# A change to a kernel

A Trainium2 kernel in raw Bass. Each change is traced through the code before it is run; then its result is given, and at the end why.

## The inputs

From the reference program:

~~~python
kernel_name = 'mk_seq_preln_d1_jaxref_r4_ec02d0'
~~~

The reference program's inputs, by name, type and shape:

~~~text
L0_attn_x: float32 [8, 1024, 256]
L0_attn_w_qkv: float32 [768, 256]
L0_attn_w_out: float32 [256, 256]
L0_attn_b_out: float32 [256]
L0_ffn_norm1_w: float32 [256]
L0_ffn_norm2_w: float32 [256]
L0_ffn_Wq: float32 [256, 256]
L0_ffn_Wdkv: float32 [128, 256]
L0_ffn_Wuk: float32 [256, 128]
L0_ffn_Wuv: float32 [256, 128]
L0_ffn_Wo: float32 [256, 256]
L0_ffn_ln_g: float32 [128]
L0_ffn_ln_b: float32 [128]
L0_ffn_gate_w: float32 [4, 256]
L0_ffn_gate_b: float32 [4]
L0_ffn_W1: float32 [4, 1024, 256]
L0_ffn_b1: float32 [4, 1024]
L0_ffn_W2: float32 [4, 256, 1024]
L0_ffn_b2: float32 [4, 256]
~~~

## The kernel

This version passes the check below. Parts that the changes do not touch are left out, as marked.

~~~python
from contextlib import ExitStack
import concourse.bass as bass
from concourse import mybir
P = 128
D = 256
HEADS, HD = 16, 16
LAT = 128
EXPERTS, HID = 4, 1024
B, T = 8, 1024
TT = T // P
DC = D // P
HC = HID // P
HALF = 512
GROUP = 4
GROUPS = HEADS // GROUP
VC = P // GROUP
PARTS = 3
TERMS = [(0, 0), (1, 0), (2, 0), (0, 1), (1, 1), (0, 2)]
STACK = len(TERMS) * HD
SCALE = 1.0 / 4.0
MASKED = -1e30
SLOTS = 3
UNROLL = 17
TILES = -(-(B * TT + EXPERTS - 1) // UNROLL) * UNROLL
GATHERED = 4
# ... lines 26 to 29 left out
ALU = mybir.AluOpType
ACT = mybir.ActivationFunctionType
AX_X = mybir.AxisListType.X
ROOT_GUESS = 0x5F3759DF
STEPS = []
# ... lines 35 to 38 left out
NSTEP = len(STEPS)
NALL = GROUPS * NSTEP
SCORE_SLOTS = [1 if w <= HALF // 2 else 2 for _, _, _, w in STEPS]
UNITS = [("q", 0), ("k", 0), ("q", 1), ("k", 1)]
def closes(s):
    i = s % NSTEP
    return i == NSTEP - 1 or STEPS[i + 1][0] != STEPS[i][0]
def project_first(q):
    items = [(0, ("getx", q)), (0, ("table", 0, q)), (9, ("stat", 0, 0, q)), (10, ("stat", 0, 1, q)), (10, ("root", 0, q)),
             (11, ("norm", 0, 0, q)), (12, ("norm", 0, 1, q)), (13, ("turn", "xt0", 0, q)),
             (14, ("turn", "xt0", 1, q))]
    for u in range(len(UNITS)):
        at = (20, 23, 33, 39)[u]
        items += [(at, ("proj", 0, u, q)), (at + 1, ("split", 0, u, 0, 0, q)), (at + 1, ("swap", 0, u, q)),
                  (at + 1, ("sine", 0, u, q)), (at + 2, ("split", 0, u, 0, 1, q)), (at + 2, ("cosine", 0, u, q)),
                  (at + 2, ("split", 0, u, 1, 0, q)), (at + 3, ("parts", 0, u, 0, q)), (at + 3, ("split", 0, u, 1, 1, q)),
                  (at + 4, ("parts", 0, u, 1, q))]
    items += [(36, ("v", 0, 0, q)), (37, ("v", 0, 1, q))]
    return sorted(items, key=lambda x: x[0])
# ... lines 58 to 65 left out
    for at, u in ((26, 0), (30, 1), (33, 2), (36, 3)):
# ... lines 67 to 70 left out
def finish(q):
    return [(2, ("turn", "yt1", 0, q)), (3, ("turn", "yt1", 1, q)), (3, ("op", 1, 0, q)), (5, ("op", 1, 1, q)),
            (5, ("stat", 2, 0, q)), (6, ("stat", 2, 1, q)), (6, ("root", 2, q)),
            (7, ("norm", 2, 0, q)), (7, ("norm", 2, 1, q)), (8, ("sum", q)), (8, ("turn", "xt2", 0, q)),
            (9, ("turn", "xt2", 1, q)), (10, ("gate", q)), (11, ("pick", q)), (12, ("rows", q))]
LARGE = ()
def spread(own, others):
    items, done = [], 0
    for n, item in enumerate(own):
        upto = (n + 1) * len(others) // len(own)
        now = others[done:upto]
        if now and now[0][0] in LARGE:
            items.append(("begin", now[0]))
        items += [item] + now
        done = upto
    return items
# ... lines 87 to 114 left out
def maxima(g, q, at):
    blocks = ([(j, qb) for j in range(0, GROUP, 2) for qb in range(TT // 2)]
              + [(j, qb) for j in range(GROUP) for qb in range(TT // 2, TT)])
    return ([(at + n // 4, ("max", 1, g, j, qb, q)) for n, (j, qb) in enumerate(blocks)]
            + [(at + 5, ("mx", 1, g, q)), (at + 5, ("maxrow", g, q))])
def merged(*lists):
    return sorted((x for items in lists for x in items), key=lambda x: x[0])
def second_attention(q, others):
    beside = [(0, ("group", 1, 1, q)), (NSTEP, ("group", 1, 2, q)), (2 * NSTEP, ("group", 1, 3, q))]
    for g in range(1, GROUPS):
        beside += maxima(g, q, NSTEP * (g - 1) + 2)
    return attention(1, q, merged(beside, others))
def items_of_start():
    alone = lambda part: [x for _, x in part]
    values = [(0, ("v", 0, 0, 1)), (0, ("v", 0, 1, 1))]
    groups = [(0, ("group", 0, 1, 0)), (NSTEP, ("group", 0, 2, 0)), (2 * NSTEP, ("group", 0, 3, 0))]
    return (alone(project_first(0)) + [("group", 0, 0, 0)]
            + attention(0, 0, merged(groups, [x for x in project_first(1) if x[1][0] != "v"]))
            + alone(values) + [("group", 0, 0, 1)])
def items_of_loop():
    groups = [(0, ("group", 0, 1, 1)), (NSTEP, ("group", 0, 2, 1)), (2 * NSTEP, ("group", 0, 3, 1)),
              (3 * NSTEP, ("group", 1, 0, 0))]
    return (attention(0, 1, merged(finish(-1), project_second(0), groups, maxima(0, 0, 3 * NSTEP + 3)))
            + second_attention(0, merged(project_first(2), [(3 * NSTEP, ("group", 0, 0, 2))])))
def items_of_end():
    alone = lambda part: [x for _, x in part]
    return (alone(merged(finish(-1), project_second(0))) + [("group", 1, 0, 0)] + alone(maxima(0, 0, 0))
            + second_attention(0, []) + alone(finish(0)))
class Plan:
    USE_SLOT = ("turn", "proj", "swap", "v", "num", "den", "max", "op", "lat", "gate")
    def __init__(self, items):
        self.items = items
        self.first_of = {}
        def number(test):
            return {x: n for n, x in enumerate(x for x in items if test(x))}
# ... lines 150 to 165 left out
        self.table = number(lambda x: x[0] == "table")
        self.rows = number(lambda x: x[0] == "rows")
        self.at = {x: n for n, x in enumerate(items)}
        self.stacked, self.maxed, count, mcount = {}, {}, [0, 0], [0, 0]
        for x in items:
            if x[0] == "group":
                count[x[2] % 2] += 18 if x[1] == 0 else 9
                self.stacked[x[1:]] = count[x[2] % 2]
            if x[0] == "maxrow":
                mcount[x[1] % 2] += 1
                self.maxed[x[1:]] = mcount[x[1] % 2]
        self.stack_total, self.max_total = count, mcount
    def job_of(self, a, u, rotated, q):
        return self.job.get(("split", a, u, rotated, 1, q))
    def last_before(self, kind_test, item):
        n = self.at[item]
        found = [x for x in self.items[:n] if kind_test(x)]
        return found[-1] if found else None
def build(nc, x, wqkv, wout, bout, norms, wq, wdkv, wuk, wuv, wo, lnp, gate, gate_b, w1, b1, w2, b2,
          cos, sin, perm, ident_f, ident_b, mask_b, before, starts, tile_ids, token_ids, no_token, zero_row, zeros, out):
    rows = nc.dram_tensor("rows", ((B + 1) * T + 1, 2 * D), F32, kind="Internal").ap()
    chosen = nc.dram_tensor("chosen", (B + 1, P, TT, EXPERTS), F32, kind="Internal").ap()
    build_sequences(nc, x, wqkv, wout, bout, norms, wq, wdkv, wuk, wuv, wo, lnp, gate, gate_b,
                    cos, sin, perm, ident_f, ident_b, mask_b, zeros, rows, chosen)
    build_experts(nc, rows, chosen, norms, w1, b1, w2, b2, ident_f, before, starts, tile_ids, token_ids, no_token,
                  zero_row, out)
def build_sequences(nc, x, wqkv, wout, bout, norms, wq, wdkv, wuk, wuv, wo, lnp, gate, gate_b,
                    cos, sin, perm, ident_f, ident_b, mask_b, zeros, rows, chosen):
    scratch = nc.dram_tensor("head_parts", (6, HEADS, PARTS, HD, T), BF16, kind="Internal").ap()
    max_scratch = nc.dram_tensor("max_parts", (2, PARTS, GROUP, T), BF16, kind="Internal").ap()
    with ExitStack() as ctx:
        def sb(name, shape, dt=F32):
            return ctx.enter_context(nc.sbuf_tensor(name, shape, dt))
        def sem(name):
            return ctx.enter_context(nc.semaphore(name))
        slots = [ctx.enter_context(nc.psum_tensor(f"slot{i}", [P, 2 * HALF], F32)) for i in range(SLOTS)]
        o_bank = ctx.enter_context(nc.psum_tensor("o_bank", [P, HALF], F32))
        t_bank = ctx.enter_context(nc.psum_tensor("t_bank", [P, HALF], F32))
        wqkv_sb = sb("wqkv_sb", [P, DC, 3 * D])
        wout_sb = sb("wout_sb", [P, DC, D])
        wq_sb = sb("wq_sb", [P, DC, D])
        wdkv_sb = sb("wdkv_sb", [P, DC, LAT])
        wuk_sb = sb("wuk_sb", [P, D])
        wuv_sb = sb("wuv_sb", [P, D])
        wo_sb = sb("wo_sb", [P, DC, D])
        gate_sb = sb("gate_sb", [P, DC, EXPERTS])
        bout_sb = sb("bout_sb", [P, D])
        gate_b_sb = sb("gate_b_sb", [P, EXPERTS])
        norms_sb = sb("norms_sb", [P, 2, DC])
        ln_sb = sb("ln_sb", [P, 2])
        perm_sb = sb("perm_sb", [P, 2, P])
        idf = sb("idf", [P, P])
        idb = sb("idb", [P, P], BF16)
        mask_sb = sb("mask_sb", [P, 2, P], BF16)
        table_sb = sb("table_sb", [P, 2, T])
        xs = sb("xs", [P, TT, D])
        y0 = sb("y0", [P, TT, D])
        xn = sb("xn", [P, TT, D])
        zs = sb("zs", [P, TT, D])
        xt = sb("xt", [P, DC, T])
        tmp = sb("tmp", [P, 4 * T])
# ... lines 227 to 242 left out
        t8 = sb("t8", [P, 6, TT])
        xn_flat = xn[:].rearrange("p t d -> p (t d)")
        latn, latt = xn_flat[:, 0:T], xn_flat[:, T:2 * T]
        maxes = sb("maxes", [P, GROUP * TT])
# ... lines 247 to 250 left out
        onehot = sb("onehot", [P, TT, EXPERTS])
        s_const = sem("s_const")
        values_padded = sem("values_padded")
        ones_written = sem("ones_written")
        slot_filled = [sem(f"slot_filled{i}") for i in range(SLOTS)]
        slot_drained = [sem(f"slot_drained{i}") for i in range(SLOTS)]
# ... lines 257 to 261 left out
        bias_added = sem("bias_added")
        cos_done = sem("cos_done")
        rot_done = sem("rot_done")
        split_done = sem("split_done")
        onehot_ready = sem("onehot_ready")
        parts_out = [sem(f"parts_out{i}") for i in range(2)]
        stack_in = [sem(f"stack_in{i}") for i in range(2)]
        pv_done = sem("pv_done")
        o_drained = sem("o_drained")
        t_filled = sem("t_filled")
        t_drained = sem("t_drained")
        max_split = sem("max_split")
        max_out = sem("max_out")
        max_in = [sem(f"max_in{i}") for i in range(2)]
        rows_out = sem("rows_out")
        in_loop = ([v_step, x_landed, residual_landed, table_landed, normed, bias_added,
                    cos_done, rot_done, split_done, onehot_ready, pv_done, o_drained, t_filled, t_drained,
                    max_split, max_out, rows_out] + slot_filled + slot_drained + parts_out + stack_in + max_in)
        consts = [(wqkv_sb, wqkv), (wout_sb, wout), (wq_sb, wq), (wdkv_sb, wdkv), (wuk_sb, wuk), (wuv_sb, wuv),
                  (wo_sb, wo), (gate_sb, gate), (bout_sb, bout), (gate_b_sb, gate_b), (norms_sb, norms),
                  (ln_sb, lnp), (perm_sb, perm), (idf, ident_f), (idb, ident_b), (mask_sb, mask_b),
                  (xs, zeros), (xn, zeros), (zs, zeros)]
        with nc.Block(no_gpsimd_drain=True) as block:
            @block.sync
            def _(sp):
                for dst, src in consts:
                    sp.dma_start(dst[:], src).then_inc(s_const, 16)
                sp.wait_ge(s_const, 16 * len(consts))
            @block.vector
            def _(dve):
                for a in range(2):
                    nc.vector.memset(vs[a][:, :, :, HD:HD + 1], 1.0).then_inc(values_padded, 1)
                nc.vector.memset(o_bank[:], 0.0).then_inc(values_padded, 1)
                dve.wait_ge(values_padded, 3)
            @block.gpsimd
            def _(pool):
                for par in range(2):
                    nc.gpsimd.memset(turned[STACK:STACK + PARTS, par, 1, :], 1.0).then_inc(ones_written, 1)
                pool.wait_ge(ones_written, 2)
        def run(items, b, starts=False):
            plan = Plan(items)
            xin = xs if starts else x_plain
            def filled(eng, key):
                n = plan.slot[key]
                eng.wait_ge(slot_filled[n % SLOTS], n // SLOTS + 1)
                return slots[n % SLOTS]
            def wait_drained(eng, key):
                n = plan.slot[key]
                eng.wait_ge(slot_drained[n % SLOTS], n // SLOTS + 1)
            def drained(key):
                return slot_drained[plan.slot[key] % SLOTS]
            def wait_normed(eng, which, q):
                eng.wait_ge(normed, plan.normed[("norm", which, 1, q)] + 1)
            def x_of(q):
                return x[bass.ds(b + q, 1)].rearrange("b (t p) d -> p (b t) d", p=P)
            def unit_before(n):
                return next(k for k, m in plan.unit.items() if m == n - 2)
            with nc.Block(no_gpsimd_drain=True) as block:
                @block.sync
                def _(sp):
                    def load_stack(dst, row, g, side, par):
                        h0 = GROUP * g
                        at = 0
                        for term in ([[0, 1, 2], [0, 1], [0]] if side == 0 else [[0], [0], [0], [1], [1], [2]]):
                            n = len(term) * HD
                            src = scratch[row, h0:h0 + GROUP, term[0]:term[-1] + 1].rearrange("h t d n -> (t d) h n")
                            sp.dma_start(dst[at:at + n, :].rearrange("p (h n) -> p h n", h=GROUP),
                                         src).then_inc(stack_in[par], 16)
                            at += n
                    out_count = [0, 0]
                    for item in items:
# ... lines 333 to 341 left out
                        elif kind == "residual":
                            if plan.last_before(lambda k: k[0] == "rows", item):
                                sp.wait_ge(rows_out, 48)
                            sp.dma_start(xs[:], x_of(q)).then_inc(residual_landed, 16)
                        elif kind == "table":
                            prior = plan.last_before(lambda k: k[0] == "cosine", item)
                            if prior:
                                sp.wait_ge(rot_done, plan.cosine[prior] + 1)
                            sp.dma_start(table_sb[:, 0, :], cos[item[1]]).then_inc(table_landed, 16)
                            sp.dma_start(table_sb[:, 1, :], sin[item[1]]).then_inc(table_landed, 16)
                        elif kind == "parts":
                            a, u, rotated = item[1:4]
                            tensor, blk = UNITS[u]
                            job = plan.job_of(a, u, rotated, q)
                            row = 4 * a + 2 * rotated * (1 - a) + (tensor == "k")
                            sp.wait_ge(split_done, job + 1)
                            for g in range(GROUPS):
                                last = plan.last_before(lambda k: k[0] == "group" and k[1:3] == (a, g), item)
                                if last and last[3] != q:
                                    sp.wait_ge(stack_in[g % 2], 16 * plan.stacked[last[1:]])
                            for t in range(PARTS):
                                sp.dma_start(scratch[row, 8 * blk:8 * blk + 8, t],
                                             parts[:, job % 2, t, :]).then_inc(parts_out[job % 2], 16)
                            out_count[job % 2] += 16 * PARTS
                        elif kind == "group":
                            a, g = item[1:3]
                            par = g % 2
                            prior = plan.last_before(lambda k: k[0] == "pv" and k[2] // NSTEP % 2 == par
                                                     and k[2] % NSTEP == NSTEP - 2, item)
                            if prior:
                                sp.wait_ge(pv_done, plan.pv[prior] + 1)
                            for i in range(2):
                                if out_count[i]:
                                    sp.wait_ge(parts_out[i], out_count[i])
                            if a == 0:
                                turn = plan.last_before(lambda k: k[0] == "turn" and k[1] == "xt0", item)
                                if turn and par == 0:
                                    filled(sp, turn)
                                for side in range(2):
                                    load_stack(plain[:, par, side], side, g, side, par)
                            for side in range(2):
                                load_stack(turned[:, par, side], 2 + 2 * a + side, g, side, par)
                        elif kind == "maxrow":
                            g = item[1]
                            par = g % 2
                            n = plan.mx[("mx", 1, g, q)]
                            sp.wait_ge(max_split, n + 1)
                            for t in range(PARTS):
                                sp.dma_start(max_scratch[par, t].rearrange("j (r n) -> (j r) n", n=P),
                                             mpart[:, t, :]).then_inc(max_out, 16)
                            sp.wait_ge(max_out, 16 * PARTS * (n + 1))
                            sp.dma_start(turned[STACK:STACK + PARTS, par, 0, :].rearrange("p (h n) -> p h n", h=GROUP),
                                         max_scratch[par]).then_inc(max_in[par], 16)
                        elif kind == "rows":
                            rows_q = rows[0:(B + 1) * T].rearrange("(b t p) c -> b p t c", b=B + 1, p=P)
                            rows_q = rows_q[bass.ds(b + q + 1, 1)].rearrange("b p t c -> (b p) t c")
                            wait_normed(sp, 2, q)
                            sp.dma_start(rows_q[:, :, 0:D], xn[:]).then_inc(rows_out, 16)
                            sp.wait_ge(onehot_ready, plan.pick[("pick", q)] + 1)
                            sp.dma_start(chosen[bass.ds(b + q + 1, 1)].rearrange("b p t e -> (b p) t e"),
                                         onehot[:]).then_inc(rows_out, 16)
                            sp.dma_start(rows_q[:, :, D:2 * D], xs[:]).then_inc(rows_out, 16)
                    for i in range(2):
                        if out_count[i]:
                            sp.wait_ge(parts_out[i], out_count[i])
                        if plan.stack_total[i]:
                            sp.wait_ge(stack_in[i], 16 * plan.stack_total[i])
                        if plan.max_total[i]:
                            sp.wait_ge(max_in[i], 16 * plan.max_total[i])
                    if plan.rows:
                        sp.wait_ge(rows_out, 48 * len(plan.rows))
                    if plan.getx:
                        sp.wait_ge(x_landed, 16 * len(plan.getx))
                    if plan.residual:
                        sp.wait_ge(residual_landed, 16 * len(plan.residual))
                    if plan.table:
                        sp.wait_ge(table_landed, 32 * len(plan.table))
                @block.tensor
                def _(pe):
                    def take(key):
                        n = plan.slot[key]
                        if n >= SLOTS:
                            pe.wait_ge(slot_drained[n % SLOTS], n // SLOTS)
                        return slots[n % SLOTS]
                    def give(key, ins):
                        ins.then_inc(slot_filled[plan.slot[key] % SLOTS], 1)
                    def part_of(key, part, n):
                        if key not in plan.begun:
                            return range(n)
                        return range(n // 2) if part == 0 else range(n // 2, n)
                    def turn(key, part):
                        what, c, q = key[1:]
                        if what == "xt0":
                            wait_normed(pe, 0, q)
                            src = lambda t: xin[:, t, c * P:(c + 1) * P]
                        elif what == "yt0":
                            src = lambda t: y0[:, t, c * P:(c + 1) * P]
                        elif what == "lt":
                            wait_normed(pe, 3, q)
                            src = lambda t: latn[:, t * P:(t + 1) * P]
                        else:
                            if what == "xt1":
# ... lines 444 to 446 left out
                            else:
                                last_ot = plan.last_before(lambda k: k[0] == "ot" and k[1] == 1, key)
                                if last_ot:
                                    pe.wait_ge(t_drained, plan.bank[last_ot] + 1)
                            src = lambda t: xn[:, t, c * P:(c + 1) * P]
                        slot = take(key)
                        for t in part_of(key, part, TT):
                            last = nc.tensor.transpose(slot[:, t * P:(t + 1) * P], src(t), idf[:])
                        if part:
                            give(key, last)
                    def project(key, part):
                        a, u, q = key[1:]
                        tensor, blk = UNITS[u]
                        if a == 1 and tensor == "k":
                            wait_drained(pe, ("turn", "lt", 0, q))
                        else:
# ... lines 463 to 465 left out
                        for half in part_of(key, part, 2):
                            cols = slice(half * HALF, (half + 1) * HALF)
                            if a == 1 and tensor == "k":
                                pairs = [(wuk_sb[:, blk * P:(blk + 1) * P], latt[:, cols])]
                            elif a == 1:
                                pairs = [(wq_sb[:, c, blk * P:(blk + 1) * P], xt[:, c, cols]) for c in range(DC)]
                            else:
                                at = (tensor == "k") * D + blk * P
                                pairs = [(wqkv_sb[:, c, at:at + P], xt[:, c, cols]) for c in range(DC)]
                            for c, (w, r) in enumerate(pairs):
# ... lines 476 to 478 left out
                    def swap(key):
                        a, u, q = key[1:]
                        wait_drained(pe, ("proj", a, u, q))
                        slot = take(key)
                        for half in range(2):
                            cols = slice(half * HALF, (half + 1) * HALF)
                            last = nc.tensor.matmul(slot[:, cols], perm_sb[:, a, :], qs[plan.swap[key] % 2][:, cols],
                                                    start=True, stop=True)
                        give(key, last)
                    def token_rows(key, part, l, w, width):
                        slot = take(key)
                        per = 2 * HALF // width
                        first = per * key[-2] if isinstance(key[-2], int) else 0
                        for i in part_of(key, part, per):
                            n = len(w)
                            for c in range(n):
                                last = nc.tensor.matmul(slot[:, i * width:(i + 1) * width], l(c, first + i), w[c],
                                                        start=c == 0, stop=c == n - 1)
                        if part:
                            give(key, last)
                    def channels(c, t):
                        return xt[:, c, t * P:(t + 1) * P]
                    def head(buf, par, side, j, rows_):
                        return buf[0:rows_, par, side, j * T:(j + 1) * T]
                    for item in items:
# ... lines 504 to 619 left out
                        elif kind == "mx":
                            wait_drained(pe, ("max", 1, item[2], GROUP - 1, TT - 1, q))
                            if plan.bank[item] >= 1:
                                pe.wait_ge(t_drained, plan.bank[item])
                            nc.tensor.transpose(t_bank[0:GROUP * TT, 0:P], maxes[:, :], idf[:]).then_inc(t_filled, 1)
                @block.scalar
                def _(act):
                    for item in items:
                        kind, q = item[0], item[-1]
                        if starts and kind in ("turn", "proj", "v"):
                            continue
                        if kind == "turn" and item[1] == "xt0":
                            slot = filled(act, item)
                            nc.scalar.activation(xt[:, item[2], :], slot[:], ACT.Copy).then_inc(drained(item), 1)
                        elif kind == "proj" and item[1] == 0:
                            n = plan.unit[item]
                            if n >= 2:
                                _, a2, u2, q2 = unit_before(n)
                                filled(act, ("swap", a2, u2, q2))
                                act.wait_ge(cos_done, n - 1)
                                if a2 == 0:
                                    act.wait_ge(split_done, plan.job_of(0, u2, 0, q2) + 1)
                            slot = filled(act, item)
                            nc.scalar.activation(qs[n % 2], slot[:], ACT.Copy).then_inc(drained(item), 1)
                        elif kind == "v" and item[1] == 0:
                            h = item[2]
                            slot = filled(act, item)
                            nc.scalar.activation(vs[0][:, 4 * h:4 * h + 4, :, 0:HD],
                                                 slot[:].rearrange("p (t h d) -> p t h d", t=4, h=HEADS),
                                                 ACT.Copy).then_inc(drained(item), 1)
                        elif kind == "num":
                            s, part = item[2:4]
                            heads = GROUP // SCORE_SLOTS[s % NSTEP]
                            w = STEPS[s % NSTEP][3]
                            n = plan.pv[("pv", item[1], s, q)]
                            if part == 0 and n >= 2:
                                act.wait_ge(pv_done, n - 1)
                            slot = filled(act, item)
                            dst = prob[:, n % 2, heads * part * HALF:heads * (part + 1) * HALF]
                            nc.scalar.activation(dst.rearrange("p (h n) -> p h n", h=heads)[:, :, 0:w],
                                                 slot[:].rearrange("p (h n) -> p h n", h=heads)[:, :, 0:w],
                                                 ACT.Exp, scale=SCALE).then_inc(drained(item), 1)
                        elif kind == "den":
                            g, j, qb = item[2:5]
                            slot = filled(act, item)
                            h = GROUP * g + j
                            nc.scalar.activation(slot[:], slot[:], ACT.Exp, scale=SCALE,
                                                 accum_out=sums[:, qb, h:h + 1]).then_inc(drained(item), 1)
                        elif kind == "pv" and closes(item[2]) and item[1] == 1:
                            n = plan.half[item]
                            act.wait_ge(pv_done, plan.pv[item] + 1)
                            if n >= 2:
                                last = plan.last_before(lambda k: k[0] == "ot", item)
                                before = plan.last_before(lambda k: k[0] == "ot", last) or last
                                act.wait_ge(t_filled, plan.bank[before] + 1)
                            nc.scalar.activation(o_sb[:, n % 2, :], o_bank[:], ACT.Copy).then_inc(o_drained, 1)
                @block.gpsimd
                def _(pool):
                    for item in items:
                        kind, q = item[0], item[-1]
                        if kind == "residual":
                            pool.wait_ge(residual_landed, 16 * (plan.residual[item] + 1))
                            nc.gpsimd.tensor_tensor(xs[:], xs[:], bout_sb[:].unsqueeze(1).to_broadcast([P, TT, D]),
                                                    ALU.add).then_inc(bias_added, 1)
                        elif kind == "proj":
                            n = plan.unit[item]
                            wait_drained(pool, item)
                            tables = plan.last_before(lambda k: k[0] == "table", item)
                            pool.wait_ge(table_landed, 32 * (plan.table[tables] + 1))
                            if n >= 1:
                                pool.wait_ge(rot_done, n)
                            nc.gpsimd.tensor_tensor(cosq, qs[n % 2], table_sb[:, 0, :], ALU.mult).then_inc(cos_done, 1)
                @block.vector
                def _(dve):
                    steps = [0]
                    def link(ins):
                        steps[0] += 1
                        ins.then_inc(v_step, 1)
                        dve.wait_ge(v_step, steps[0])
                    def token_stats(which, part, q):
                        if which == 0 and part == 0:
                            dve.wait_ge(x_landed, 16 * (plan.getx[("getx", q)] + 1))
                        src = {0: lambda t: xin[:, t, :], 1: lambda t: xs[:, t, :], 2: lambda t: zs[:, t, :],
                               3: lambda t: latn[:, t * P:(t + 1) * P]}[which]
                        for t in range(4 * part, 4 * part + 4):
                            ins = nc.vector.bn_stats(stats[:, t, :], src(t))
                        link(ins)
                        for t in range(4 * part, 4 * part + 4):
                            ins = nc.vector.bn_aggr(mv[:, t, :], stats[:, t, :])
                        link(ins)
# ... lines 710 to 911 left out
def build_experts(nc, rows, chosen, norms, w1, b1, w2, b2, ident_f, before, starts, tile_ids, token_ids, no_token,
                  zero_row, out):
    table = nc.dram_tensor("token_of_slot", (P * TILES, 1), U32, kind="Internal").ap()
    out_rows = out.rearrange("b t d -> (b t) d")
    NT = B * TT
    with ExitStack() as ctx:
        def sb(name, shape, dt=F32):
            return ctx.enter_context(nc.sbuf_tensor(name, shape, dt))
        def sem(name):
            return ctx.enter_context(nc.semaphore(name))
        def pb(name, shape):
            return ctx.enter_context(nc.psum_tensor(name, shape, F32))
# ... lines 924 to 931 left out
        norms_sb = sb("norms2_sb", [P, 2, DC])
        idf = sb("idf2", [P, P])
# ... lines 934 to 960 left out
        s_const = sem("s_const2")
# ... lines 962 to 981 left out
        consts = [(norms_sb, norms), (idf, ident_f), (before_sb, before), (starts_sb, starts),
                  (tile_ids_sb, tile_ids), (token_ids_sb, token_ids)]
        with nc.Block() as block:
            @block.sync
            def _(sp):
                for dst, src in consts:
                    sp.dma_start(dst[:], src).then_inc(s_const, 16)
                sp.dma_start(oh[:].rearrange("p (b t) e -> p b t e", b=B),
                             chosen[1:].rearrange("b p t e -> p b t e")).then_inc(s_const, 16)
                sp.dma_start(table.rearrange("(p t) o -> p (t o)", p=P), no_token).then_inc(table_cleared, 16)
                sp.dma_start(rows[(B + 1) * T:], zero_row).then_inc(table_cleared, 16)
                for e in range(EXPERTS):
                    sp.dma_start(w1_sb[:, e], w1[e]).then_inc(w_landed, 16)
                    sp.dma_start(w2_sb[:, e], w2[e]).then_inc(w_landed, 16)
                sp.dma_start(b1_sb[:], b1).then_inc(w_landed, 16)
                sp.dma_start(b2_sb[:], b2).then_inc(w_landed, 16)
                sp.wait_ge(scattered, 16 * NT)
                sp.dma_start(tokens[:], table.rearrange("(p t) o -> p (t o)", p=P)).then_inc(tokens_in, 16)
                sp.wait_ge(tokens_in, 16)
            @block.tensor
            def _(pe):
                pe.wait_ge(s_const, 16 * (len(consts) + 1))
                oh_flat = oh[:].rearrange("p t e -> p (t e)")
                nc.tensor.matmul(h_ps[:, 0:NT * EXPERTS], before_sb[:, 0, :], oh_flat, start=True, stop=True)
                nc.tensor.matmul(h_ps[:, HALF:HALF + NT * EXPERTS], before_sb[:, 1, :], oh_flat,
                                 start=True, stop=True).then_inc(ranked, 1)
            @block.vector
            def _(dve):
                steps = [0]
                def link(ins):
                    steps[0] += 1
                    ins.then_inc(d_step, 1)
                    dve.wait_ge(d_step, steps[0])
                dve.wait_ge(ranked, 1)
                rank = h_ps[:, 0:NT * EXPERTS].rearrange("p (t e) -> p t e", e=EXPERTS)
                total = h_ps[:, HALF:HALF + NT * EXPERTS].rearrange("p (t e) -> p t e", e=EXPERTS)
                a, z = upto
                link(nc.vector.tensor_copy(a[:], total))
                n = 1
                while n < NT:
                    nc.vector.tensor_copy(z[:, 0:n, :], a[:, 0:n, :])
                    link(nc.vector.tensor_tensor(z[:, n:, :], a[:, n:, :], a[:, 0:NT - n, :], ALU.add))
                    a, z = z, a
                    n *= 2
                link(nc.vector.tensor_tensor(passed[:], starts_sb[:].unsqueeze(1).to_broadcast([P, EXPERTS, NT]),
                                             a[:, NT - 1, :].unsqueeze(2).to_broadcast([P, EXPERTS, NT]), ALU.is_lt))
                link(nc.vector.reduce_sum(tiles[:], passed[:], AX_X))
                link(nc.vector.tensor_copy(ends[:], tiles[:]))
                for e in range(1, EXPERTS):
                    link(nc.vector.tensor_tensor(ends[:, e:e + 1], ends[:, e - 1:e], tiles[:, e:e + 1], ALU.add))
                link(nc.vector.tensor_tensor(first[:], ends[:], tiles[:], ALU.subtract))
                link(nc.vector.tensor_scalar(first[:], first[:], float(P), None, ALU.mult))
                link(nc.vector.tensor_tensor(slot_of[:], total, a[:], ALU.subtract))
                link(nc.vector.tensor_tensor(slot_of[:], rank, slot_of[:], ALU.subtract))
                link(nc.vector.tensor_tensor(slot_of[:], slot_of[:], first[:].unsqueeze(1).to_broadcast([P, NT, EXPERTS]),
                                             ALU.add))
                link(nc.vector.tensor_tensor(slot_of[:], slot_of[:], oh[:], ALU.mult))
                link(nc.vector.reduce_sum(slot_f[:], slot_of[:], AX_X))
                link(nc.vector.tensor_copy(slot_i[:], slot_f[:]))
                link(nc.vector.tensor_scalar(slot_lo[:], slot_i[:], P - 1, None, ALU.bitwise_and))
                link(nc.vector.tensor_scalar(slot_hi[:], slot_i[:], P.bit_length() - 1, None, ALU.logical_shift_right))
                nc.vector.scalar_tensor_tensor(out=place[:], in0=slot_lo[:], scalar=float(TILES), in1=slot_hi[:],
                                               op0=ALU.mult, op1=ALU.add).then_inc(placed, 1)
                link(nc.vector.tensor_scalar(tile_expert_f[:], tile_ids_sb[:], ends[:, 0:1], None, ALU.is_ge))
                for e in range(1, EXPERTS - 1):
                    link(nc.vector.scalar_tensor_tensor(out=tile_expert_f[:], in0=tile_ids_sb[:], scalar=ends[:, e:e + 1],
                                                        in1=tile_expert_f[:], op0=ALU.is_ge, op1=ALU.add))
                nc.vector.tensor_copy(tile_expert[:], tile_expert_f[:]).then_inc(experts_ready, 1)
                dve.wait_ge(experts_ready, 1)
                dve.wait_ge(tokens_in, 16)
                link(nc.vector.tensor_scalar(out_tokens[:], tokens[:], -float(T), None, ALU.add))
            @block.gpsimd
            def _(pool):
                pool.wait_ge(placed, 1)
                pool.wait_ge(table_cleared, 32)
                for t in range(NT):
                    pool.indirect_dma_start(table, bass.IndirectOffsetOnAxis(ap=place[:, t:t + 1], axis=0),
                                            token_ids_sb[:, t:t + 1], None).then_inc(scattered, 16)
        in_loop = ([now_ready, x_turned, x_drained, h_made, h_drained, h_turned, ht_drained, y_made, y_based, y_added])
        def over_rounds(r, i, n):
            return r * (16 * len(range(i, UNROLL, GATHERED))) + 16 * n
        with nc.Fori(0, TILES // UNROLL, 1) as r:
            with nc.Block() as block:
                @block.gpsimd
                def _(pool):
                    def gather(k):
                        if k >= GATHERED:
                            pool.wait_ge(y_added, k - GATHERED + 1)
                        pool.indirect_dma_start(
                            xg[:, k % GATHERED, :], None, rows,
                            bass.IndirectOffsetOnAxis(ap=now[:, k:k + 1], axis=0)).then_inc(gathered[k % GATHERED], 16)
                    def store(k):
                        pool.wait_ge(y_added, k + 1)
                        pool.indirect_dma_start(
                            out_rows, bass.IndirectOffsetOnAxis(ap=now_out[:, k:k + 1], axis=0),
                            yo[:, k % GATHERED, :], None, bounds_check=B * T - 1,
                            oob_is_err=False).then_inc(stored[k % GATHERED], 16)
                    nc.gpsimd.tensor_copy(now[:], tokens[:, bass.ds(r * UNROLL, UNROLL)]).then_inc(now_ready, 1)
                    nc.gpsimd.tensor_copy(now_out[:], out_tokens[:, bass.ds(r * UNROLL, UNROLL)]).then_inc(now_ready, 1)
                    pool.wait_ge(now_ready, 2)
                    for k in range(GATHERED):
                        gather(k)
                    for k in range(UNROLL):
                        store(k)
                        if k + GATHERED < UNROLL:
                            gather(k + GATHERED)
                    for i in range(GATHERED):
                        pool.wait_ge(stored[i], over_rounds(r, i, len(range(i, UNROLL, GATHERED))))
                @block.tensor
                def _(pe):
                    def turn_x(k):
                        pe.wait_ge(gathered[k % GATHERED], over_rounds(r, k % GATHERED, k // GATHERED + 1))
                        if k >= 2:
                            pe.wait_ge(x_drained, k - 1)
                        for c in range(DC):
                            last = nc.tensor.transpose(x_ps[k % 2][:, c * P:(c + 1) * P],
                                                       xg[:, k % GATHERED, c * P:(c + 1) * P], idf[:])
                        last.then_inc(x_turned, 1)
                    def hidden(k, e):
                        pe.wait_ge(x_drained, k + 1)
                        if k >= 1:
                            pe.wait_ge(h_drained, k)
                        for half in range(2):
                            for c in range(DC):
                                w = w1_sb[:, bass.ds(e, 1), c * HID + half * HALF:c * HID + (half + 1) * HALF]
                                last = nc.tensor.matmul(h_ps[:, half * HALF:(half + 1) * HALF],
                                                        xgt[:, k % 2, c * P:(c + 1) * P],
                                                        w.rearrange("p e n -> p (e n)"), start=c == 0, stop=c == DC - 1)
                        last.then_inc(h_made, 1)
                    def turn_h(k):
                        pe.wait_ge(h_drained, k + 1)
                        if k >= 1:
                            pe.wait_ge(ht_drained, k)
                        for c in range(HC):
                            last = nc.tensor.transpose(ht_ps[:, c, :], hs[:, k % 2, c * P:(c + 1) * P], idf[:])
                        last.then_inc(h_turned, 1)
                    def outputs(k, e):
                        pe.wait_ge(ht_drained, k + 1)
                        if k >= 2:
                            pe.wait_ge(y_added, k - 1)
                        for c in range(HC):
                            w = w2_sb[:, bass.ds(e, 1), c * D:(c + 1) * D]
                            last = nc.tensor.matmul(y_ps[k % 2][:, 0:D], hst[:, k % 2, c, :],
                                                    w.rearrange("p e n -> p (e n)"), start=c == 0, stop=c == HC - 1)
                        last.then_inc(y_made, 1)
                    experts = {}
                    turn_x(0)
                    pe.wait_ge(w_landed, 16 * (2 * EXPERTS + 2))
                    for k in range(UNROLL + 1):
                        if k < UNROLL:
                            experts[k] = pe.value_load(tile_expert[0:1, bass.ds(r * UNROLL + k, 1)], min_val=0,
                                                       max_val=EXPERTS - 1)
                            if k + 1 < UNROLL:
                                turn_x(k + 1)
                            hidden(k, experts[k])
                        if k >= 1:
                            outputs(k - 1, experts[k - 1])
                        if k < UNROLL:
                            turn_h(k)
                @block.scalar
                def _(act):
                    def move_x(k):
                        act.wait_ge(x_turned, k + 1)
                        if k >= 2:
                            act.wait_ge(h_made, k - 1)
                        for c in range(DC):
                            ins = nc.scalar.activation(xgt[:, k % 2, c * P:(c + 1) * P], x_ps[k % 2][:, c * P:(c + 1) * P],
                                                       ACT.Copy, scale=norms_sb[:, 1, c:c + 1])
                        ins.then_inc(x_drained, 1)
                    move_x(0)
                    for k in range(UNROLL):
                        if k + 1 < UNROLL:
                            move_x(k + 1)
                        act.wait_ge(h_turned, k + 1)
                        if k >= 2:
                            act.wait_ge(y_made, k - 1)
                        nc.scalar.activation(hst[:, k % 2], ht_ps[:], ACT.Relu).then_inc(ht_drained, 1)
                @block.vector
                def _(dve):
                    dve.wait_ge(w_landed, 16 * (2 * EXPERTS + 2))
                    for k in range(UNROLL + 1):
                        if k < UNROLL:
                            e = dve.value_load(tile_expert[0:1, bass.ds(r * UNROLL + k, 1)], min_val=0,
                                               max_val=EXPERTS - 1)
                            dve.wait_ge(h_made, k + 1)
                            if k >= 2:
                                dve.wait_ge(h_turned, k - 1)
                            nc.vector.tensor_tensor(hs[:, k % 2, :], h_ps[:],
                                                    b1_sb[:, bass.ds(e, 1), :].rearrange("p e n -> p (e n)"),
                                                    ALU.add).then_inc(h_drained, 1)
                            if k >= GATHERED:
                                dve.wait_ge(stored[k % GATHERED], over_rounds(r, k % GATHERED, k // GATHERED))
                            nc.vector.tensor_tensor(yo[:, k % GATHERED, :], xg[:, k % GATHERED, D:2 * D],
                                                    b2_sb[:, bass.ds(e, 1), :].rearrange("p e n -> p (e n)"),
                                                    ALU.add).then_inc(y_based, 1)
                        if k >= 1:
                            j = k - 1
                            dve.wait_ge(y_made, j + 1)
                            dve.wait_ge(y_based, j + 1)
                            nc.vector.tensor_tensor(yo[:, j % GATHERED, :], y_ps[j % 2][:, 0:D],
                                                    yo[:, j % GATHERED, :], ALU.add).then_inc(y_added, 1)
# ... lines 1183 to 1185 left out
def kernel(L0_attn_x, L0_attn_w_qkv, L0_attn_w_out, L0_attn_b_out, L0_ffn_norm1_w, L0_ffn_norm2_w, L0_ffn_Wq,
# ... lines 1187 to 1192 left out
    def chunked(w):
        w = np.asarray(w)
        return np.ascontiguousarray(w.T.reshape(-1, P, w.shape[0]).transpose(1, 0, 2))
    def columns(v):
        v = np.asarray(v)
        v = v.reshape(*v.shape[:-1], -1, P)
        return np.ascontiguousarray(np.moveaxis(v, -1, 0))
    def every_partition(v):
        return np.ascontiguousarray(np.broadcast_to(np.asarray(v), (P, np.asarray(v).shape[-1])))
    f32 = np.float32
    half = HD // 2
    pos = np.arange(T, dtype=f32)
    i = np.arange(half, dtype=f32)
    theta0 = (10000.0 ** ((-2.0 * (i - 1.0) / HD).astype(np.float64))).astype(f32)
    theta1 = (1.0 / (10000.0 ** (np.arange(half) / half)).astype(f32)).astype(f32)
    row = np.arange(P)
    d = row % HD
    angle0 = (pos[None, :] * theta0[d // 2][:, None]).astype(np.float64)
    angle1 = (pos[None, :] * theta1[d % half][:, None]).astype(np.float64)
    sign0 = np.where(d % 2 == 0, 1.0, -1.0)[:, None]
    sign1 = np.where(d < half, -1.0, 1.0)[:, None]
    cos = np.stack([np.cos(angle0), np.cos(angle1)], 0).astype(f32)
    sin = np.stack([np.sin(angle0) * sign0, np.sin(angle1) * sign1], 0).astype(f32)
    perm = np.zeros((P, 2, P), f32)
    perm[row ^ 1, 0, row] = 1
    perm[row ^ half, 1, row] = 1
    ident = np.eye(P, dtype=f32)
    at = np.arange(P)
    keys_first = np.where(at[:, None] > at[None, :], MASKED, 0.0)
    mask = np.stack([keys_first, keys_first.T], 1)
    before = np.stack([at[:, None] < at[None, :], np.ones((P, P), bool)], 1).astype(f32)
    NT = B * TT
    token_ids = (T + at[:, None] + P * np.arange(NT)[None, :]).astype(np.uint32)
    W1, W2 = np.asarray(L0_ffn_W1), np.asarray(L0_ffn_W2)
    arrays = {
        "x": np.concatenate([np.asarray(L0_attn_x), np.asarray(L0_attn_x)[:1]]),
        "wqkv": chunked(L0_attn_w_qkv), "wout": chunked(L0_attn_w_out), "bout": every_partition(L0_attn_b_out),
        "norms": columns(np.stack([np.asarray(L0_ffn_norm1_w), np.asarray(L0_ffn_norm2_w)])),
        "wq": chunked(L0_ffn_Wq), "wdkv": chunked(L0_ffn_Wdkv), "wuk": chunked(L0_ffn_Wuk)[:, 0],
        "wuv": chunked(L0_ffn_Wuv)[:, 0], "wo": chunked(L0_ffn_Wo),
        "lnp": np.ascontiguousarray(np.stack([np.asarray(L0_ffn_ln_g), np.asarray(L0_ffn_ln_b)], 1)),
        "gate": chunked(L0_ffn_gate_w), "gate_b": every_partition(L0_ffn_gate_b),
        "w1": np.stack([chunked(W1[e]).reshape(P, -1) for e in range(EXPERTS)]),
        "b1": np.broadcast_to(np.asarray(L0_ffn_b1), (P, EXPERTS, HID)),
        "w2": np.stack([chunked(W2[e]).reshape(P, -1) for e in range(EXPERTS)]),
        "b2": np.broadcast_to(np.asarray(L0_ffn_b2), (P, EXPERTS, D)),
        "zeros": np.zeros((P, TT, D), f32), "before": before, "starts": every_partition(np.arange(NT, dtype=f32) * P),
        "tile_ids": every_partition(np.arange(TILES, dtype=f32)), "token_ids": token_ids,
        "no_token": np.full((P, TILES), (B + 1) * T, np.uint32), "zero_row": np.zeros((1, 2 * D), f32),
        "cos": cos, "sin": sin, "perm": perm,
        "ident_f": ident, "ident_b": ident.astype(ml_dtypes.bfloat16), "mask_b": mask.astype(ml_dtypes.bfloat16),
    }
    nc = bacc.Bacc("TRN2", target_bir_lowering=False, num_devices=1)
    args = {}
    for name, a in arrays.items():
        arrays[name] = a = np.ascontiguousarray(a)
        args[name] = nc.dram_tensor("in_" + name, a.shape, mybir.dt.from_np(a.dtype), kind="ExternalInput").ap()
    out = nc.dram_tensor("out_x", (B, T, D), F32, kind="ExternalOutput").ap()
    build(nc, **args, out=out)
    r = run_bass_kernel_spmd(nc, [{"in_" + n: a for n, a in arrays.items()}], core_ids=[0])
    return r.results[0]["out_x"]
~~~

## The check

Each version is built for the chip and then run in the instruction-level simulator with its race detector on. The run must end, and the outputs must be finite and agree with the reference within bounds. A version can fail by a data race, a semaphore race, a deadlock, NaN or inf, wrong values, a read of memory that it has not written, or a refusal by the build. The simulator fills memory that was never written with NaN and refuses most reads of bytes that still belong to an earlier tile.

## Change 1, to the kernel above

~~~diff
--- before.py
+++ after.py
@@ -182,15 +182,15 @@
         found = [x for x in self.items[:n] if kind_test(x)]
         return found[-1] if found else None
 def build(nc, x, wqkv, wout, bout, norms, wq, wdkv, wuk, wuv, wo, lnp, gate, gate_b, w1, b1, w2, b2,
-          cos, sin, perm, ident_f, ident_b, mask_b, before, starts, tile_ids, token_ids, no_token, zero_row, zeros, out):
+          cos, sin, perm, ident_f, ident_b, mask_b, before, starts, tile_ids, token_ids, no_token, zero_row, out):
     rows = nc.dram_tensor("rows", ((B + 1) * T + 1, 2 * D), F32, kind="Internal").ap()
     chosen = nc.dram_tensor("chosen", (B + 1, P, TT, EXPERTS), F32, kind="Internal").ap()
     build_sequences(nc, x, wqkv, wout, bout, norms, wq, wdkv, wuk, wuv, wo, lnp, gate, gate_b,
-                    cos, sin, perm, ident_f, ident_b, mask_b, zeros, rows, chosen)
+                    cos, sin, perm, ident_f, ident_b, mask_b, rows, chosen)
     build_experts(nc, rows, chosen, norms, w1, b1, w2, b2, ident_f, before, starts, tile_ids, token_ids, no_token,
                   zero_row, out)
 def build_sequences(nc, x, wqkv, wout, bout, norms, wq, wdkv, wuk, wuv, wo, lnp, gate, gate_b,
-                    cos, sin, perm, ident_f, ident_b, mask_b, zeros, rows, chosen):
+                    cos, sin, perm, ident_f, ident_b, mask_b, rows, chosen):
     scratch = nc.dram_tensor("head_parts", (6, HEADS, PARTS, HD, T), BF16, kind="Internal").ap()
     max_scratch = nc.dram_tensor("max_parts", (2, PARTS, GROUP, T), BF16, kind="Internal").ap()
     with ExitStack() as ctx:
@@ -277,10 +277,9 @@
         in_loop = ([v_step, x_landed, residual_landed, table_landed, normed, bias_added,
                     cos_done, rot_done, split_done, onehot_ready, pv_done, o_drained, t_filled, t_drained,
                     max_split, max_out, rows_out] + slot_filled + slot_drained + parts_out + stack_in + max_in)
-        consts = [(wqkv_sb, wqkv), (wout_sb, wout), (wq_sb, wq), (wdkv_sb, wdkv), (wuk_sb, wuk), (wuv_sb, wuv),
-                  (wo_sb, wo), (gate_sb, gate), (bout_sb, bout), (gate_b_sb, gate_b), (norms_sb, norms),
-                  (ln_sb, lnp), (perm_sb, perm), (idf, ident_f), (idb, ident_b), (mask_sb, mask_b),
-                  (xs, zeros), (xn, zeros), (zs, zeros)]
+        consts = [(wqkv_sb, wqkv), (idf, ident_f), (idb, ident_b), (mask_sb, mask_b), (perm_sb, perm)]
+        late_consts = [(wout_sb, wout), (wq_sb, wq), (wdkv_sb, wdkv), (wuk_sb, wuk), (wuv_sb, wuv), (wo_sb, wo),
+                       (gate_sb, gate), (bout_sb, bout), (gate_b_sb, gate_b), (norms_sb, norms), (ln_sb, lnp)]
         with nc.Block(no_gpsimd_drain=True) as block:
             @block.sync
             def _(sp):
@@ -292,7 +291,9 @@
                 for a in range(2):
                     nc.vector.memset(vs[a][:, :, :, HD:HD + 1], 1.0).then_inc(values_padded, 1)
                 nc.vector.memset(o_bank[:], 0.0).then_inc(values_padded, 1)
-                dve.wait_ge(values_padded, 3)
+                for tensor in (xn, zs):
+                    nc.vector.memset(tensor[:], 0.0).then_inc(values_padded, 1)
+                dve.wait_ge(values_padded, 5)
             @block.gpsimd
             def _(pool):
                 for par in range(2):
@@ -364,6 +365,9 @@
                                              parts[:, job % 2, t, :]).then_inc(parts_out[job % 2], 16)
                             out_count[job % 2] += 16 * PARTS
                         elif kind == "group":
+                            if starts and item == ("group", 0, 0, 0):
+                                for dst, src in late_consts:
+                                    sp.dma_start(dst[:], src).then_inc(s_const, 16)
                             a, g = item[1:3]
                             par = g % 2
                             prior = plan.last_before(lambda k: k[0] == "pv" and k[2] // NSTEP % 2 == par
@@ -401,6 +405,8 @@
                             sp.dma_start(chosen[bass.ds(b + q + 1, 1)].rearrange("b p t e -> (b p) t e"),
                                          onehot[:]).then_inc(rows_out, 16)
                             sp.dma_start(rows_q[:, :, D:2 * D], xs[:]).then_inc(rows_out, 16)
+                    if starts:
+                        sp.wait_ge(s_const, 16 * (len(consts) + len(late_consts)))
                     for i in range(2):
                         if out_count[i]:
                             sp.wait_ge(parts_out[i], out_count[i])
@@ -1236,7 +1242,7 @@
         "b1": np.broadcast_to(np.asarray(L0_ffn_b1), (P, EXPERTS, HID)),
         "w2": np.stack([chunked(W2[e]).reshape(P, -1) for e in range(EXPERTS)]),
         "b2": np.broadcast_to(np.asarray(L0_ffn_b2), (P, EXPERTS, D)),
-        "zeros": np.zeros((P, TT, D), f32), "before": before, "starts": every_partition(np.arange(NT, dtype=f32) * P),
+        "before": before, "starts": every_partition(np.arange(NT, dtype=f32) * P),
         "tile_ids": every_partition(np.arange(TILES, dtype=f32)), "token_ids": token_ids,
         "no_token": np.full((P, TILES), (B + 1) * T, np.uint32), "zero_row": np.zeros((1, 2 * D), f32),
         "cos": cos, "sin": sin, "perm": perm,
~~~

### Trace

1. Hunks in order.
 - `build` and `build_sequences` lose the parameter `zeros`.
 - `consts` shrinks from 19 pairs to 5: wqkv_sb, idf, idb, mask_sb, perm_sb. `late_consts` holds 11 weights. The zero loads of xs, xn and zs go.
 - The first block's vector stream gains two memsets, of xn and zs, on `values_padded`. The wait moves from 3 to 5.
 - The sync stream of a starting `run` issues the late loads at `("group", 0, 0, 0)`, with increments on `s_const`.
 - The same stream later waits for `16 * (len(consts) + len(late_consts))`.
 - The host array `zeros` goes.

2. Do the argument lists still match? `build(nc, **args, out=out)` passes every key of `arrays`. The key `zeros` leaves the dictionary and the signature together. The call to `build_sequences` ends in `mask_b, rows, chosen`, as does its definition. `build_experts` took no `zeros`. The names agree.

3. Are all tensors still loaded? The old list has wqkv, wout, wq, wdkv, wuk, wuv, wo, gate, bout, gate_b, norms, lnp, perm, idf, idb, mask: 16 real pairs, plus three zero loads. The new lists have 5 + 11 = 16, and each old real pair occurs once. Destinations and sources keep their shapes, so the DMA operands are of the old form.

4. Values on `s_const`. The first block issues 5 DMAs and waits for 80, which is their complete sum, before that block ends. The late loads are issued in a later block, so they cannot supply part of the 80. They bring 11 * 16 = 176, and the later wait is 16 * 16 = 256. `s_const` is absent from `in_loop`, the list whose name and contents mark the semaphores reused by the loop, and no printed line clears it. The wait therefore needs exactly 80 + 176. Could an intermediate value be mistaken for completion? Only full sums are waited on, which fits the Trainium skill's DMA page: a DMA's data has landed only at its full count, and completion among DMAs is not FIFO.

5. Is the new issue branch reached exactly once? `items_of_start` adds `("group", 0, 0, 0)` after `project_first(0)`. Its other groups are (0,1,0), (0,2,0), (0,3,0) and (0,0,1). The tuple comparison matches only the first. The loop and end have the default `starts=False`, so they neither issue nor wait again. The call that passes `starts=True` is left out, but the parameter exists for it in the passing code.

6. Can the added waits hang? The late DMAs wait on nothing themselves and sit ahead of the group's own waits for parts_out. They do not change `out_count` or `stack_in`. The new wait comes after every item of the sync stream has been issued, so no engine needs anything from sync beyond it except the end of the block. It depends only on DMA completions, so no cycle forms.

7. Who reads the late tensors during the start? The start consists of `project_first(0)`, `attention(0, 0, ...)`, `project_first(1)` without its v items until the end, and four groups plus one.
 - Projection with a = 0 uses `wqkv_sb`, which is early. `swap` uses `perm_sb`, early. Transposes use `idf`, early.
 - `wq_sb` and `wuk_sb` are chosen only for a == 1.
 - The pool stream reads `bout_sb` only for `residual`. `project_first` has no such item, and the name belongs to the second projection.
 - `norm` and `turn` of stage 0: the printed scalar form of `turn xt0` is a plain Copy without `norms_sb`, so no weight of stage 0 is applied there. The start's copy runs on another engine in left-out lines, but must compute the same xt.
 - gate, wo and the weights of the latent normalisation belong to `gate`, `op` and `turn lt`, none of which `project_first` holds.
 The bodies of `attention` and `project_second` are partly left out. `wout_sb` is the one item that an unseen first-layer `op` could need; its output projection belongs with the residual and yt0, and no printed line puts it in the start.

8. Are the late tensors ordered for the loop? The sync stream waits for 256 before leaving the starting block, and other engines enter the next block after it. This is the same block boundary by which the first block's loads on sync reach the tensor engine. Every loop read thus follows a completed wait.

9. xs without zeros. For the start, `xin = xs if starts`, and `token_stats` waits for `x_landed` before reading `xin[:, t, :]`. `getx` is left out, but its completion must cover all 8 t of xin, which is xs here. `getx` runs for q = 0 and q = 1. The first loop trip then carries `finish(-1)`, whose `sum` and `rows` use xs before `residual` of q = 0 overwrites it. By then xs holds written, finite values from the start. It did so in the passing version as well, since the start overwrote the zeros. The `rows` item writes slice b + q + 1 = 0, while `token_ids` start at T and `chosen[1:]` skips slice 0. So those values reach no output.

10. xn and zs. `finish(-1)` reads xn in `turn yt1` and zs in `op 1`, so they need contents on the first trip. The memsets write `tensor[:]`, both [P, TT, D] fp32, full tensors in SBUF; a vector memset on them is legal. latn and latt are views of xn and are covered as well. Does anything else write them in that block? The sync loads no longer do, and the pool memset touches `turned`. No conflict remains.

11. Values on `values_padded`: two vs memsets, one o_bank, two new ones, so 5, matching the wait. The stream is complete before the block ends, so later writers on other engines are ordered behind it. No printed line elsewhere waits on this semaphore.

12. Do late writes overlap other buffers? Each late destination is its own `sb` allocation, opened once. Allocation sizes do not change, so there is no space question. DRAM sources are only read.

13. Weighing. The riskiest new accesses are the late weight loads running beside the start's compute. The early `wqkv_sb`/`perm_sb` choice and the wait for 256 close them as far as the printed lines go. The second is xs on the dummy trip, closed by `xin = xs if starts` with `getx`. The small remaining risk lies in the left-out bodies that might read a late weight in the start. The forecast is a pass.

Verdict before the run: it passes the check (chance of passing: 90 in 100).

### Result

The version passed the check.

## Why change 1 passed

A near version failed with a data race:

~~~text
RaceCondition: Serialization hazard (Pool instruction with Q7 core 0 writing SBUF partitions 96-111 then Pool instruction with Q7 core 6 writing SBUF partitions 96-111): the earlier instruction is Pool instruction #6 and engine Pool is only synchronized with Pool instructions through #4 when the current instruction issues; two Q7 cores both reading, or both writing, the same 16 SBUF partitions at the same time can corrupt data and hang the Pool engine (seen on trn2 hardware). Make the Pool engine wait for the earlier instruction's completion before it issues the current one.
Earlier instruction:
[cut]
~~~

From that version to this one:

~~~diff
--- before.py
+++ after.py
@@ -292,12 +292,12 @@
                     nc.vector.memset(vs[a][:, :, :, HD:HD + 1], 1.0).then_inc(values_padded, 1)
                 nc.vector.memset(o_bank[:], 0.0).then_inc(values_padded, 1)
-                dve.wait_ge(values_padded, 3)
+                for tensor in (xn, zs):
+                    nc.vector.memset(tensor[:], 0.0).then_inc(values_padded, 1)
+                dve.wait_ge(values_padded, 5)
             @block.gpsimd
             def _(pool):
                 for par in range(2):
                     nc.gpsimd.memset(turned[STACK:STACK + PARTS, par, 1, :], 1.0).then_inc(ones_written, 1)
-                for tensor in (xn, zs):
-                    nc.gpsimd.memset(tensor[:], 0.0).then_inc(ones_written, 1)
-                pool.wait_ge(ones_written, 4)
+                pool.wait_ge(ones_written, 2)
         def run(items, b, starts=False):
             plan = Plan(items)
~~~

The easiest place to break was the replacement of the zero loads of `xn` and `zs` by memsets. Here they run on the vector engine: `for tensor in (xn, zs): nc.vector.memset(tensor[:], 0.0)`. The near version had the same loop as `nc.gpsimd.memset`, directly behind the memsets of `turned[STACK:STACK + PARTS, par, 1, :]`.

`STACK` is 6 * 16 = 96, so those start at partition 96 and Q7 core 0 writes there. A memset of all 128 partitions starts at 0, so core 6 writes 96 to 111. The message names this pair of cores; the instructions are likely the second `turned` memset and the memset of `xn`. The near version's only wait, `pool.wait_ge(ones_written, 4)`, came after all four memsets.

The deciding rule comes from the message: two Q7 cores must not both read or both write the same 16 partitions at once, even in different tensors. In this version Pool keeps only the two `turned` memsets, both starting at 96 and so with the same core map, then `pool.wait_ge(ones_written, 2)`. The vector stream writes separate tensors and ends with `dve.wait_ge(values_padded, 5)`, for 2 + 1 + 2 increments. The late weights are completed by the wait for 16 * (5 + 11) = 256.

The trace in hindsight. The forecast was right. Steps 4, 6 and 8 decide the late loads, and steps 10 and 11 the memsets. Step 10 checks only that the Pool memset "touches `turned`", a different buffer; it never asks which Q7 cores write which partitions, the hazard that the choice of the vector engine avoids. Steps 7 and 9 rest partly on left-out lines: the first-layer `op`, the start's copy of xt, the handling of `getx`, and the place of `residual` in `project_second`. The result settles for the simulator that the start needs no late weight too early and that `xs` without zeros is sound there; nothing was run on a chip.

To carry over. When initial fills move from DMA to an engine's memsets, check on Pool whether neighbouring instructions with different start partitions give the same 16 partitions to different Q7 cores without a wait between them, even if the tensors differ.
